# Graph attention: edge projections, segment softmax sums, layer norms, linear layers

A Trainium2 kernel in raw Bass, and a series of changes to it. Each change is traced through the code, then its result is given.

Each of the five engines runs its own program inside one `nc.Block`, and semaphores alone order them. A first part counts edges per bin with `mask` and `count`, and Vector turns the counts into a destination row for each edge in `place_i`. A block loop then transposes edge rows on TensorE, projects them to values and scores, biases them on Vector into `row`, and scatters them by GpSimd into the DRAM table `binned_rows`. A step loop reads the binned rows back, builds one-hot matrices in `hot`, takes exponentials on ScalarE, and adds weighted sums into `acc`; a last loop over batches does the norms and linear layers. All matmul output goes through the eight banks of `ps`, which ScalarE and Vector read under semaphore waits.

## The inputs

The reference program's inputs, by name, type and shape:

~~~text
x: float32 [6250, 256]
src: int32 [100000]
dst: int32 [100000]
edge_attr_256: float32 [100000, 256]
L0_gnn_W_v2e: float32 [256, 256]
L0_gnn_b_v2e: float32 [256]
L0_gnn_W_K: float32 [256, 256]
L0_gnn_b_K: float32 [256]
L0_gnn_W_V: float32 [256, 256]
L0_gnn_b_V: float32 [256]
L0_gnn_att_r: float32 [1, 8, 32]
L0_gnn_ln0_g: float32 [256]
L0_gnn_ln0_b: float32 [256]
L0_gnn_ln1_g: float32 [256]
L0_gnn_ln1_b: float32 [256]
L0_gnn_W_rff: float32 [256, 256]
L0_gnn_b_rff: float32 [256]
L0_gnn_W_upd: float32 [512, 256]
L0_gnn_b_upd: float32 [256]
~~~

## The kernel

This version passes the check below. Parts that the changes do not touch are left out, as marked.

~~~python
import concourse.bass as bass
from concourse import mybir
from concourse.bass import ds
from contextlib import ExitStack
FP32 = mybir.dt.float32
BF16 = mybir.dt.bfloat16
I16 = mybir.dt.int16
I32 = mybir.dt.int32
ALU = mybir.AluOpType
ACT = mybir.ActivationFunctionType
AX = mybir.AxisListType
P = 128
D = 256
KC = D // P
H = 8
C = D // H
EPS = 1e-5
SLOPE = 0.2
DENOM_MIN = 1e-16
SPAN = 30.0
FAR = -float(2 ** 100)
T = 4
BLOCK = T * P
VA = D + H
ROW = VA + 1
BANK = 512
def gnn_kernel(nc, x, src, edge, W_v2e, b_v2e, W_K, b_K, W_V, b_V, att_r, ln0_g, ln0_b, ln1_g,
# ... lines 28 to 43 left out
    rows = nc.dram_tensor("binned_rows", (n_row, ROW), FP32).ap()
# ... lines 45 to 49 left out
    with ctx:
        def sb(name, shape, dt=FP32):
            return ctx.enter_context(nc.sbuf_tensor(name, shape, dt))
        def sem(name):
            return ctx.enter_context(nc.semaphore(name))
# ... lines 55 to 58 left out
        w_upd = sb("w_upd", [P, 2 * KC, D])
        b_in = sb("b_in", [P, KC])
        b_in_rows = sb("b_in_rows", [KC, P])
        att = sb("att", [P, D])
# ... lines 63 to 99 left out
        ends_i = sb("ends_i", [P, 8], I32)
        mid = sb("mid", [P, 1])
        steps_c = sb("steps_c", [P, 1])
        steps_in = sb("steps_in", [P, 1])
# ... lines 104 to 112 left out
        def take(*shape):
            n = 1
            for k in shape:
                n *= k
            free[0] += n
            assert free[0] <= 12544
            v = late[:, free[0] - n:free[0]]
            names = "abc"[:len(shape)]
            if len(shape) == 1:
                return v
            return v.rearrange(f"p ({' '.join(names)}) -> p {' '.join(names)}",
                               **{m: k for m, k in zip(names, shape)})
        e_in = take(2, T * D)
        e_t = take(2, KC, BLOCK)
        x_t = take(2, KC, BLOCK)
        row = take(2, T, ROW)
        free[0] = 0
        y = take(batch, D)
        z = take(batch, D)
        xr_slot = take(batch, D)
        y_t = take(batch * KC, P)
        xr_t = take(batch * KC, P)
        res = take(batch, D)
        den = sb("den", [P, batch, H])
        rec = sb("rec", [P, batch, H])
        stats = sb("stats", [P, batch, 6])
        mv = sb("mv", [P, batch, 2])
        sd = sb("sd", [P, batch])
        rstd = sb("rstd", [P, batch])
        at = sb("at", [P, 2, T], I32)
        fill = row[:, 0, :, :].rearrange("p t d -> p (t d)")
        hi = sb("hi", [P, T, H])
        lo = sb("lo", [P, T, H])
        ext = sb("ext", [P, 2 * H])
        ext_all = sb("ext_all", [P, 2 * H])
        span = sb("span", [P, H])
        span1 = sb("span1", [P, 1])
        wide = sb("wide", [P, 1], I32)
        shift = sb("shift", [P, n_bin + 1, H])
        meta = sb("meta", [P, T, H + 1])
        seg_m = sb("seg_m", [P, T])
        outside = sb("outside", [P, T, P], BF16)
        spread = sb("spread", [P, H, P])
        seg_max = sb("seg_max", [P, H])
        pause = sb("pause", [P, 2])
        seg_r = sb("seg_r", [P, 2, T])
        off = sb("off", [P, 2, T, H])
        wv = sb("wv", [P, 2, T, VA])
        ps = ctx.enter_context(nc.psum_tensor("ps", [P, 8, BANK], FP32))
        params_in = sem("params_in")
        wk_in = sem("wk_in")
        src_in = sem("src_in")
        consts = sem("consts")
        folded = sem("folded")
        v_link = sem("v_link")
        src_cast = sem("src_cast")
        src_turned = sem("src_turned")
        masks_made = sem("masks_made")
        counted = sem("counted")
        totals_up = sem("totals_up")
        tot_c_up, tot_c_down = sem("tot_c_up"), sem("tot_c_down")
        ends_up = sem("ends_up")
        steps_down, steps_up = sem("steps_down"), sem("steps_up")
        passed_down, passed_up = sem("passed_down"), sem("passed_up")
        tables = sem("tables")
        filled, fill_set = sem("filled"), sem("fill_set")
        e_here = [sem("e_here0"), sem("e_here1")]
        e_turned, e_t_here = sem("e_turned"), sem("e_t_here")
        x_up, x_t_here = sem("x_up"), sem("x_t_here")
        va_up, va_taken = sem("va_up"), sem("va_taken")
        row_ready = sem("row_ready")
        v_score = sem("v_score")
        row_meta = sem("row_meta")
        sent = [sem("sent0"), sem("sent1")]
        ext_ready, ext_reduced, wide_known = sem("ext_ready"), sem("ext_reduced"), sem("wide_known")
        meta_in, meta_used = sem("meta_in"), sem("meta_used")
        v_max, outside_made, spread_made = sem("v_max"), sem("outside_made"), sem("spread_made")
        scores_up = sem("scores_up")
# ... lines 191 to 197 left out
        acc_clear = sem("acc_clear")
        b_in_turned, b_in_here = sem("b_in_turned"), sem("b_in_here")
        consts_made, runs_made, puts_made = sem("consts_made"), sem("runs_made"), sem("puts_made")
        normed = [sem(f"normed{n}") for n in range(3)]
        affine = [sem(f"affine{n}") for n in range(2)]
# ... lines 203 to 215 left out
        def every(v):
            return v.rearrange("(o n) -> o n", o=1).broadcast_to([P, v.shape[0]])
        with nc.Block() as block:
            @block.sync
            def _(sp):
# ... lines 221 to 231 left out
                def load_block(of, u):
                    sp.dma_start(e_in[:, u, :], of).then_inc(e_here[u], 16)
# ... lines 234 to 245 left out
                sp.wait_ge(filled, 16)
                sp.wait_ge(tables, 1)
                sp.wait_ge(wide_known, 1)
                far = sp.value_load(wide[0:1, 0:1], min_val=0, max_val=1)
# ... lines 250 to 254 left out
                def load_step(i, u):
                    g = sp.value_load(group_of_i[0:1, ds(i, 1)], min_val=0, max_val=n_block - 1)
                    sp.dma_start(loaded[:, u, :, :].rearrange("p t d -> p (t d)"), rows_g[g])\
                      .then_inc(loaded_in[u], 16)
# ... lines 259 to 264 left out
                def batch_rows(t, k):
                    return t[0:(n_bin - 1) * P, :].rearrange("(b p) d -> p b d", p=P)[:, ds(k * batch, batch), :]
# ... lines 267 to 279 left out
                sp.nop().then_inc(xr_here, 16)
                sp.wait_ge(normed[2], n_batch)
                sp.dma_start(out[k * batch * P:full, :].rearrange("(b p) d -> p b d", p=P),
                             res[:, 0:batch - 1, :]).then_inc(res_sent, 16)
                sp.dma_start(out[full:n_seg, :], res[0:short, batch - 1, :]).then_inc(res_sent, 16)
                sp.wait_ge(res_sent, 16 * (n_batch + 1))
            @block.gpsimd
            def _(pool):
                pool.iota(col[:, :], [[1, P]], base=0, channel_multiplier=0,
                          allow_small_or_imprecise_dtypes=True).then_inc(consts, 1)
                pool.iota(diff[:, :], [[1, P]], base=0, channel_multiplier=-1,
                          allow_small_or_imprecise_dtypes=True).then_inc(consts, 1)
                pool.iota(step_no[:, :], [[1, n_step]], base=0, channel_multiplier=0,
                          allow_small_or_imprecise_dtypes=True).then_inc(consts, 1)
                pool.memset(ones[:, :], 1.0).then_inc(consts, 1)
                pool.memset(eps[:, :], EPS).then_inc(consts, 1)
                pool.memset(fill, float(P * (n_bin + 1))).then_inc(fill_set, 1)
                pool.wait_ge(fill_set, 1)
                pool.dma_start(rows[n_edge:n_row, :].rearrange("(p t) d -> p (t d)", t=T),
                               fill[0:(n_row - n_edge) // T, :]).then_inc(filled, 16)
                pool.wait_ge(filled, 16)
                pool.wait_ge(tables, 1)
                bound = pool.to_reg(n_row - 1)
                with pool.Fori(0, n_block // 2) as t:
                    for u in range(2):
                        pool.wait_ge(sent[u], 16 * T * t)
                        pool.tensor_copy(at[:, u, :], place_i[:, ds((2 * t + u) * T, T)])\
                            .then_inc(row_meta, 1)
                        pool.tensor_copy(row[:, u, :, VA:ROW],
                                         seg_f[:, ds(2 * t + u, 1), :].rearrange("p o t -> p t o"))\
                            .then_inc(row_meta, 1)
                        pool.wait_ge(row_ready, 2 * t + u + 1)
                        pool.wait_ge(row_meta, 4 * t + 2 * u + 2)
                        pool.wait_ge(tables, 1)
                        for j in range(T):
                            pool.indirect_dma_start(
                                rows, bass.IndirectOffsetOnAxis(ap=at[:, u, j:j + 1], axis=0),
                                row[:, u, j, :], None, bounds_check=bound, oob_is_err=False)\
                                .then_inc(sent[u], 16)
                pool.wait_ge(ext_ready, 1)
                pool.partition_all_reduce(ext_all[:, :], ext[:, :], P, bass.bass_isa.ReduceOp.max)\
                    .then_inc(ext_reduced, 1)
                pool.memset(acc[:, :, :], 0.0).then_inc(acc_clear, 1)
                with pool.Fori(0, n_step // 4) as q:
                    for u in range(4):
                        i, v = 4 * q + u, u % 2
                        pool.wait_ge(sums_up, 4 * q + (u + 1))
                        pool.wait_ge(loaded_in[u], 16 * q + 16)
                        pool.tensor_tensor(seg_r[:, v, :], loaded[:, u, :, VA],
                                           first_seg[:, ds(i, 1)].to_broadcast([P, T]), ALU.subtract)\
                            .then_inc(seg_r_made, 1)
                        pool.wait_ge(seg_r_made, 4 * q + (u + 1))
                        pool.wait_ge(tables, 1)
                        for j in range(T):
                            last = pool.tensor_scalar(hot[:, v, j, :], col[:, :], seg_r[:, v, j:j + 1], None,
                                                      ALU.is_equal)
                        last.then_inc(hot_made, 1)
                with pool.Fori(0, n_batch) as k:
                    for n, (to, gain, bias) in enumerate(((y, g0, c0), (z, g1, c1))):
                        pool.wait_ge(normed[n], k + 1)
                        pool.tensor_tensor(to, to, gain[:, :].unsqueeze(1).to_broadcast([P, batch, D]),
                                           ALU.mult).then_inc(p_link, 1)
                        pool.wait_ge(p_link, 2 * k + (n + 1))
                        pool.tensor_tensor(to, to, bias[:, :].unsqueeze(1).to_broadcast([P, batch, D]),
                                           ALU.add).then_inc(affine[n], 1)
            @block.scalar
            def _(act):
                act.dma_start(w_k[:, :, :], W_K.rearrange("(k p) n -> p k n", p=P)).then_inc(wk_in, 16)
                act.dma_start(att[:, :], every(att_r.rearrange("a h c -> (a h c)"))).then_inc(wk_in, 16)
                act.dma_start(b_k[:, :], every(b_K)).then_inc(wk_in, 16)
                act.dma_start(b_in_rows[:, :], b_v2e.rearrange("(k p) -> k p", p=P)).then_inc(wk_in, 16)
                act.wait_ge(b_in_turned, 1)
                act.activation(b_in[:, :], ps[:, 3, 0:KC], ACT.Copy).then_inc(b_in_here, 1)
                for b in range(n_bin):
                    act.wait_ge(masks_made, b + 1)
                    if b >= 2:
                        act.wait_ge(counted, b - 1)
                    act.activation(spare[:, b % 2, :], mask[:, b, :], ACT.Copy, accum_out=count[:, b:b + 1])\
                       .then_inc(counted, 1)
                def take_edges(i, v, n):
                    act.wait_ge(e_turned, n + 1)
                    act.wait_ge(x_up, n + 1)
                    for k in range(KC):
                        last = act.activation(e_t[:, v, k, :], ps[:, k, :], ACT.Copy)
                    last.then_inc(e_t_here, 1)
                def take_hidden(i, v, n):
                    act.wait_ge(x_up, n + 3)
                    act.wait_ge(va_up, n + 1)
                    for k in range(KC):
                        last = act.activation(x_t[:, v, k, :], ps[:, 2 + k, :], ACT.Relu,
                                              bias=b_in[:, k:k + 1])
                    last.then_inc(x_t_here, 1)
                act.wait_ge(b_in_here, 1)
                take_edges(0, 0, 0)
                with act.Fori(0, n_block // 2 - 1) as t:
                    for u in range(2):
                        take_edges(None, 1 - u, 2 * t + (u + 1))
                        take_hidden(None, u, 2 * t + u)
                take_edges(n_block - 1, 1, n_block - 1)
                take_hidden(n_block - 2, 0, n_block - 2)
                take_hidden(n_block - 1, 1, n_block - 1)
                def turned_hot(n, v):
                    act.wait_ge(hot_turned, n + 1)
                    act.wait_ge(shift_up, n + 1)
                    act.activation(hot_t[:, v, :, :], ps[:, v, :].rearrange("p (t e) -> p t e", t=T),
                                   ACT.Copy).then_inc(hot_t_here, 1)
                def exps(n, v):
                    act.wait_ge(off_made, n + 1)
                    act.wait_ge(sums_up, n + 1)
                    act.activation(wv[:, v, :, D:VA], off[:, v, :, :], ACT.Exp).then_inc(exp_made, 1)
                with act.Fori(0, n_step // 4) as q:
                    for u in range(4):
                        turned_hot(4 * q + u, u % 2)
                        if u:
                            exps(4 * q + (u - 1), (u - 1) % 2)
                    exps(4 * q + 3, 1)
                def root(n):
                    act.wait_ge(var_ready, n + 1)
                    act.activation(sd[:, :], mv[:, :, 1], ACT.Sqrt, bias=eps[:, 0:1]).then_inc(root_made, 1)
                def take_turned(to, n):
                    act.wait_ge(turned5, n + 1)
                    act.activation(to, ps[:, 0:4, :].rearrange("p a n -> p (a n)")[:, 0:batch * KC * P]
                                   .rearrange("p (a n) -> p a n", n=P), ACT.Copy).then_inc(turned5_here, 1)
                with act.Fori(0, n_batch) as k:
                    root(3 * k)
                    take_turned(xr_t, 3 * k)
                    take_turned(y_t, 3 * k + 1)
                    root(3 * k + 1)
                    act.wait_ge(affine[1], k + 1)
                    act.activation(z, z, ACT.Relu).then_inc(z_ready, 1)
                    take_turned(y_t, 3 * k + 2)
                    root(3 * k + 2)
            @block.tensor
            def _(pe):
                pe.nop().then_inc(x_up, 2)
                pe.nop().then_inc(va_up, 2)
                pe.nop().then_inc(sums_up, 2)
                pe.nop().then_inc(shift_up, 2)
                pe.wait_ge(consts_made, 1)
                pe.wait_ge(src_cast, 1)
                for s in range(2):
                    for j in range(T):
                        last = pe.transpose(
                            ps[:, s, j * half:(j + 1) * half],
                            src_f[0:half, s, :].rearrange("b (p t) -> b t p", t=T)[:, j, :],
                            ident[0:half, 0:half])
                last.then_inc(src_turned, 1)
                pe.wait_ge(wk_in, 64)
                pe.transpose(ps[:, 3, 0:KC], b_in_rows[:, :], ident[0:KC, 0:KC]).then_inc(b_in_turned, 1)
                pe.wait_ge(counted, n_bin)
                pe.wait_ge(b_in_here, 1)
                pe.matmul(ps[:, 2, 0:n_bin], before[:, :], count[:, :], start=True, stop=True)
                pe.matmul(ps[:, 2, 64:64 + n_bin], ones[:, :], count[:, :], start=True, stop=True)
                pe.matmul(ps[0:n_bin, 2, 128:129], count[:, :], ones[:, 0:1], start=True, stop=True)\
                  .then_inc(totals_up, 1)
                nb = n_bin
                pe.wait_ge(tot_c_down, 1)
                pe.matmul(ps[0:nb, 3, 16:17], upto[0:nb, 0:nb], tot_c[0:nb, :], start=True, stop=True)
                pe.matmul(ps[0:nb, 3, 17:18], before[0:nb, 0:nb], tot_c[0:nb, :], start=True, stop=True)\
                  .then_inc(ends_up, 1)
                pe.wait_ge(steps_down, 1)
                pe.matmul(ps[0:nb, 3, 32:33], upto[0:nb, 0:nb], steps_c[0:nb, :], start=True, stop=True)\
                  .then_inc(steps_up, 1)
                pe.wait_ge(passed_down, 1)
                pe.matmul(ps[:, 0, 0:n_step], ones[0:nb, :], passed[0:nb, :], start=True, stop=True)
                pe.matmul(ps[:, 1, 0:n_step], mid_w[0:nb, :], passed[0:nb, :], start=True, stop=True)\
                  .then_inc(passed_up, 1)
                pe.wait_ge(tables, 1)
                pe.wait_ge(params_in, 16 * (len(params) + len(rows_of)))
                def turn(u, here, n):
                    pe.wait_ge(e_here[u], here)
                    pe.wait_ge(e_t_here, n)
                    for k in range(KC):
                        for j in range(T):
                            at_ = j * D + k * P
                            last = pe.transpose(ps[:, k, j * P:(j + 1) * P], e_in[:, u, at_:at_ + P],
                                                ident[:, :])
                    last.then_inc(e_turned, 1)
                def hidden(u, n):
                    pe.wait_ge(e_t_here, n + 1)
                    pe.wait_ge(x_t_here, n)
                    for m in range(KC):
                        for k in range(KC):
                            last = pe.matmul(ps[:, 2 + m, :], w_in[:, k, m * P:(m + 1) * P], e_t[:, u, k, :],
                                             start=(k == 0), stop=(k == KC - 1))
                    last.then_inc(x_up, 1)
                def values(u, n):
                    pe.wait_ge(x_t_here, n + 1)
                    pe.wait_ge(va_taken, n)
                    for j in range(T):
                        for k in range(KC):
                            last = pe.matmul(ps[:, 4 + j, 0:VA], x_t[:, u, k, j * P:(j + 1) * P], w_va[:, k, :],
                                             start=(k == 0), stop=(k == KC - 1))
                    last.then_inc(va_up, 1)
# ... lines 474 to 500 left out
                def turn_hot(n, v):
                    pe.wait_ge(hot_made, n + 1)
                    pe.wait_ge(hot_t_here, n)
                    for j in range(T):
                        last = pe.transpose(ps[:, v, j * P:(j + 1) * P], hot[:, v, j, :], ident[:, :])
                    last.then_inc(hot_turned, 1)
                def edge_shifts(n, v, i):
                    b = pe.value_load(bin_of_i[0:1, ds(i, 1)], min_val=0, max_val=n_bin)
                    pe.wait_ge(hot_t_here, n + 1)
                    pe.wait_ge(v_off, n + 1)
                    for j in range(T):
                        last = pe.matmul(ps[:, 2 + v, j * H:(j + 1) * H], hot_t[:, v, j, :], shift[:, b, :],
                                         start=True, stop=True)
                    last.then_inc(shift_up, 1)
                def sums(n, v):
                    pe.wait_ge(wv_made, n + 1)
                    pe.wait_ge(sums_added, n + 1)
                    for j in range(T):
                        last = pe.matmul(ps[:, 4 + v, 0:VA], hot[:, v, j, :], wv[:, v, j, :],
                                         start=(j == 0), stop=(j == T - 1))
                    last.then_inc(sums_up, 1)
# ... lines 522 to 528 left out
                def turn_rows(of, n):
                    pe.wait_ge(turned5_here, n)
                    for b in range(batch):
                        for k in range(KC):
                            a = (b * KC + k) * P
                            last = pe.transpose(ps[:, a // BANK, a % BANK:a % BANK + P],
                                                of[:, b, k * P:(k + 1) * P], ident[:, :])
                    last.then_inc(turned5, 1)
                def product(terms, n):
                    pe.wait_ge(banks5_free, n + 1)
                    for b in range(batch):
                        a = b * D
                        for m, (left, w, c) in enumerate(terms):
                            last = pe.matmul(ps[:, 4 + a // BANK, a % BANK:a % BANK + D],
                                             left[:, b * KC + c % KC, :], w[:, c, :],
                                             start=(m == 0), stop=(m == len(terms) - 1))
                    last.then_inc(product_up, 1)
# ... lines 546 to 560 left out
            def _(vec):
                done = [0]
                def link(ins):
                    done[0] += 1
                    ins.then_inc(v_link, 1)
                    vec.wait_ge(v_link, done[0])
# ... lines 567 to 578 left out
                vec.tensor_tensor(fold[:, 0:KC, :], w_k[:, :, :],
                                  att[:, :].unsqueeze(1).to_broadcast([P, KC, D]), ALU.mult)
                link(vec.tensor_tensor(fold[:, KC, :], b_k[:, :], att[:, :], ALU.mult))
                for k in range(KC):
                    vec.tensor_reduce(w_va[:, k, D:VA], fold[:, k, :].rearrange("p (h c) -> p h c", h=H),
# ... lines 584 to 587 left out
                for s in range(2):
                    last = vec.tensor_copy(seg_f[:, s * half:(s + 1) * half, :],
                                           ps[:, s, 0:T * half].rearrange("p (t b) -> p b t", t=T))
                link(last)
                link(vec.memset(seg_f[0:repeated // T, n_block - 1, :], float(P * (n_bin + 1))))
                link(vec.tensor_copy(seg_i[:, :], seg_f[:, :, :].rearrange("p b t -> p (b t)")))
                link(vec.tensor_scalar(bin_i[:, :], seg_i[:, :], P.bit_length() - 1, None,
                                       ALU.logical_shift_right))
                link(vec.tensor_copy(bin_h[:, :], bin_i[:, :]))
                for b in range(n_bin):
                    vec.tensor_scalar(mask[:, b, :], bin_h[:, :], float(b), None, ALU.is_equal)\
                       .then_inc(masks_made, 1)
                vec.wait_ge(totals_up, 1)
                vec.tensor_copy(tot_c[0:n_bin, :], ps[0:n_bin, 2, 128:129]).then_inc(tot_c_down, 1)
                link(vec.tensor_copy(total[:, :], ps[:, 2, 64:64 + n_bin]))
                link(vec.tensor_tensor_scan(upto_bin[:, :], total[:, :], total[:, :], 0.0, ALU.add, ALU.bypass))
                link(vec.tensor_tensor(start_at[:, :], upto_bin[:, :], total[:, :], ALU.subtract))
                link(vec.tensor_tensor(start_at[:, :], start_at[:, :], ps[:, 2, 0:n_bin], ALU.add))
                nb = n_bin
                vec.wait_ge(ends_up, 1)
                vec.tensor_scalar(ends_i[0:nb, 0:1], ps[0:nb, 3, 16:17], float(BLOCK - 1), None, ALU.add)
                vec.tensor_copy(ends_i[0:nb, 1:2], ps[0:nb, 3, 17:18])
                link(vec.tensor_copy(ends_i[0:nb, 2:3], ps[0:nb, 3, 16:17]))
                lb = BLOCK.bit_length() - 1
                vec.tensor_scalar(ends_i[0:nb, 4:6], ends_i[0:nb, 0:2], lb, None, ALU.logical_shift_right)
                link(vec.tensor_scalar(ends_i[0:nb, 6:7], ends_i[0:nb, 2:3], BLOCK - 1, None, ALU.bitwise_and))
                link(vec.tensor_copy(ends[0:nb, 0:3], ends_i[0:nb, 4:7]))
                vec.tensor_tensor(steps_c[0:nb, :], ends[0:nb, 0:1], ends[0:nb, 1:2], ALU.subtract)\
                   .then_inc(steps_down, 1)
                link(vec.tensor_scalar(mid[0:nb, :], ends[0:nb, 2:3], 1.0, None, ALU.min))
                vec.tensor_scalar(mid_w[0:nb, :], ones[0:nb, :], mid[0:nb, 0:1], None, ALU.mult)
                vec.wait_ge(steps_up, 1)
                link(vec.tensor_copy(steps_in[0:nb, :], ps[0:nb, 3, 32:33]))
                vec.tensor_scalar(passed[0:nb, :], step_no[0:nb, :], steps_in[0:nb, 0:1], None, ALU.is_ge)\
                   .then_inc(passed_down, 1)
                runs = [ps[:, 4:6, :].rearrange("p a n -> p (a n)")[:, 0:n_tile],
                        ps[:, 6:8, :].rearrange("p a n -> p (a n)")[:, 0:n_tile]]
                def put(b):
                    vec.wait_ge(runs_made, b + 1)
                    vec.wait_ge(puts_made, b)
                    vec.copy_predicated(place[:, :], mask[:, b, :], runs[b % 2]).then_inc(puts_made, 1)
                for b in range(n_bin):
                    if b >= 2:
                        vec.wait_ge(puts_made, b - 1)
                    vec.tensor_tensor_scan(runs[b % 2], mask[:, b, :], mask[:, b, :], start_at[:, b:b + 1],
                                           ALU.add, ALU.bypass).then_inc(runs_made, 1)
                    if b:
                        put(b - 1)
                put(n_bin - 1)
                vec.wait_ge(puts_made, n_bin)
                vec.tensor_scalar(place_i[:, :], place[:, :], -1.0, None, ALU.add)
                vec.wait_ge(passed_up, 1)
                vec.tensor_copy(bin_of[:, :], ps[:, 0, 0:n_step])
                link(vec.tensor_tensor(group_of[:, :], step_no[:, :], ps[:, 1, 0:n_step], ALU.subtract))
                vec.tensor_scalar(first_seg[:, :], bin_of[:, :], float(P), None, ALU.mult)
                vec.tensor_copy(bin_of_i[:, :], bin_of[:, :])
                vec.tensor_scalar(group_of_i[:, :], group_of[:, :], float(n_block - 1), 0.0, ALU.min, ALU.max)\
                   .then_inc(tables, 1)
                vec.memset(hi[:, :, :], -3.0e38)
                vec.memset(lo[:, :, :], 3.0e38).then_inc(v_score, 1)
                vec.wait_ge(filled, 16)
                vec.wait_ge(folded, 1)
                vec.wait_ge(params_in, 16 * (len(params) + len(rows_of)))
                with vec.Fori(0, n_block // 2) as t:
                    for u in range(2):
                        vec.wait_ge(va_up, 2 * t + (u + 3))
                        vec.wait_ge(sent[u], 16 * T * t)
                        vec.tensor_tensor(row[:, u, :, 0:VA], ps[:, 4:8, 0:VA],
                                          b_va[:, :].unsqueeze(1).to_broadcast([P, T, VA]), ALU.add)\
                           .then_inc(va_taken, 1)
                        vec.wait_ge(va_taken, 2 * t + (u + 1))
                        s = row[:, u, :, D:VA]
                        vec.scalar_tensor_tensor(s, s, SLOPE, s, ALU.mult, ALU.max).then_inc(row_ready, 1)
                        vec.wait_ge(row_ready, 2 * t + (u + 1))
                        vec.wait_ge(v_score, 2 * t + (u + 1))
                        vec.tensor_tensor(hi[:, :, :], hi[:, :, :], s, ALU.max)
                        vec.tensor_tensor(lo[:, :, :], lo[:, :, :], s, ALU.min).then_inc(v_score, 1)
                vec.wait_ge(v_score, n_block + 1)
                vec.tensor_reduce(ext[:, 0:H], hi[:, :, :].rearrange("p t h -> p h t"), AX.X, ALU.max)
                link(vec.tensor_reduce(ext[:, H:2 * H], lo[:, :, :].rearrange("p t h -> p h t"), AX.X, ALU.min))
                vec.tensor_scalar(ext[:, H:2 * H], ext[:, H:2 * H], -1.0, None, ALU.mult).then_inc(ext_ready, 1)
                vec.wait_ge(ext_reduced, 1)
                vec.tensor_copy(shift[:, :, :], ext_all[:, 0:H].unsqueeze(1).to_broadcast([P, n_bin + 1, H]))
                link(vec.tensor_tensor(span[:, :], ext_all[:, 0:H], ext_all[:, H:2 * H], ALU.add))
                link(vec.tensor_reduce(span1[:, :], span[:, :], AX.X, ALU.max))
                vec.tensor_scalar(wide[:, :], span1[:, :], SPAN, None, ALU.is_gt).then_inc(wide_known, 1)
                vec.wait_ge(wide_known, 1)
                far = vec.value_load(wide[0:1, 0:1], min_val=0, max_val=1)
                with vec.If(far > 0):
                    vec.memset(shift[:, :, :], FAR).then_inc(v_max, 1)
                    with vec.Fori(0, n_step) as i:
# ... lines 679 to 700 left out
                        vec.nop().then_inc(meta_used, 1)
                vec.memset(mid[:, :], 1.0).then_inc(shifts_known, 1)
                def offsets(n, u):
                    v = u % 2
                    vec.wait_ge(shift_up, n + 3)
                    vec.tensor_tensor(off[:, v, :, :], loaded[:, u, :, D:VA],
                                      ps[:, 2 + v, 0:T * H].rearrange("p (t h) -> p t h", t=T), ALU.subtract)\
                       .then_inc(v_off, 1)
                    vec.wait_ge(v_off, n + 3)
                    vec.tensor_scalar(off[:, v, :, :], off[:, v, :, :], 0.0, None, ALU.min).then_inc(off_made, 1)
                def weigh(n, u):
                    v = u % 2
                    vec.wait_ge(exp_made, n + 1)
                    vec.tensor_tensor(
                        wv[:, v, :, 0:D].rearrange("p t (h c) -> p t h c", h=H),
                        loaded[:, u, :, 0:D].rearrange("p t (h c) -> p t h c", h=H),
                        wv[:, v, :, D:VA].unsqueeze(3).to_broadcast([P, T, H, C]), ALU.mult)\
                       .then_inc(wv_made, 1)
                def add_sums(n, u, i):
                    v = u % 2
                    b = vec.value_load(bin_of_i[0:1, ds(i, 1)], min_val=0, max_val=n_bin)
                    vec.wait_ge(sums_up, n + 3)
                    vec.wait_ge(sums_added, n + 2)
                    vec.tensor_tensor(acc[:, b, :], acc[:, b, :], ps[:, 4 + v, 0:VA], ALU.add)\
                       .then_inc(sums_added, 1)
                vec.wait_ge(acc_clear, 1)
                with vec.Fori(0, n_step // 4) as q:
                    for u in range(4):
                        offsets(4 * q + u, u)
                        if u:
                            weigh(4 * q + (u - 1), u - 1)
                        if u > 1:
                            add_sums(4 * q + (u - 2), u - 2, 4 * q + (u - 2))
                    weigh(4 * q + 3, 3)
                    add_sums(4 * q + 2, 2, 4 * q + 2)
                    add_sums(4 * q + 3, 3, 4 * q + 3)
                vec.wait_ge(sums_added, n_step + 2)
                LINKS = 24
                with vec.Fori(0, n_batch) as k:
                    at_ = [0]
                    def link5(ins):
                        at_[0] += 1
                        ins.then_inc(v_link5, 1)
                        vec.wait_ge(v_link5, LINKS * k + at_[0])
                    def norm(to, of, n, done_):
                        for b in range(batch):
                            last = vec.bn_stats(stats[:, b, :], of[:, b, :])
                        link5(last)
                        vec.wait_ge(tables, 1)
                        for b in range(batch):
                            last = vec.bn_aggr(mv[:, b, :], stats[:, b, :])
                        last.then_inc(var_ready, 1)
                        vec.wait_ge(root_made, 3 * k + (n + 1))
                        link5(vec.reciprocal(rstd[:, :], sd[:, :]))
                        for b in range(batch):
                            last = vec.tensor_scalar(to[:, b, :], of[:, b, :], mv[:, b, 0:1], rstd[:, b:b + 1],
                                                     ALU.subtract, ALU.mult)
                        last.then_inc(done_, 1)
                    s = acc[:, ds(k * batch, batch), :]
                    link5(vec.tensor_scalar(den[:, :, :], s[:, :, D:VA], DENOM_MIN, None, ALU.max))
                    link5(vec.reciprocal(rec[:, :, :], den[:, :, :]))
                    link5(vec.tensor_tensor(y.rearrange("p b (h c) -> p b h c", h=H),
                                            s[:, :, 0:D].rearrange("p b (h c) -> p b h c", h=H),
                                            rec[:, :, :].unsqueeze(3).to_broadcast([P, batch, H, C]), ALU.mult))
                    link5(vec.tensor_tensor(y, y, att[:, :].unsqueeze(1).to_broadcast([P, batch, D]), ALU.add))
                    norm(y, y, 0, normed[0])
                    up = ps[:, 4:8, :].rearrange("p a n -> p (a n)")[:, 0:batch * D].rearrange(
                        "p (b n) -> p b n", n=D)
                    def bias_relu_add(to, bias, rest, n):
                        vec.wait_ge(product_up, 2 * k + (n + 1))
                        vec.tensor_tensor(to, up, bias[:, :].unsqueeze(1).to_broadcast([P, batch, D]), ALU.add)\
                           .then_inc(banks5_free, 1)
                        vec.wait_ge(banks5_free, 2 * k + (n + 2))
                        link5(vec.scalar_tensor_tensor(to, to, 0.0, rest, ALU.max, ALU.add))
                    bias_relu_add(z, brff, y, 0)
                    norm(z, z, 1, normed[1])
                    vec.wait_ge(res_sent, 16 * k)
                    bias_relu_add(res, bupd, xr_slot, 1)
                    norm(res, res, 2, normed[2])
                    while at_[0] < LINKS:
                        at_[0] += 1
                        vec.nop().then_inc(v_link5, 1)
_INS = ["x", "src", "edge_attr_256", "L0_gnn_W_v2e", "L0_gnn_b_v2e", "L0_gnn_W_K", "L0_gnn_b_K",
        "L0_gnn_W_V", "L0_gnn_b_V", "L0_gnn_att_r", "L0_gnn_ln0_g", "L0_gnn_ln0_b", "L0_gnn_ln1_g",
        "L0_gnn_ln1_b", "L0_gnn_W_rff", "L0_gnn_b_rff", "L0_gnn_W_upd", "L0_gnn_b_upd"]
def kernel(**inputs):
# ... lines 787 to 791 left out
    for name in _INS:
        a = np.ascontiguousarray(inputs[name])
        arrays[f"in_{name}"] = a
        args.append(nc.dram_tensor(f"in_{name}", a.shape, mybir.dt.from_np(a.dtype), kind="ExternalInput").ap())
    args.append(nc.dram_tensor("out_0", inputs["x"].shape, FP32, kind="ExternalOutput").ap())
# ... lines 797 to 800 left out
~~~

## The check

Each version is built for the chip and then run in the instruction-level simulator with its race detector on. The run must end, and the outputs must be finite and agree with the reference within bounds. A version can fail by a data race (a PSUM bank conflict among them), a semaphore race, a deadlock, NaN or inf, wrong values, a read of memory that it has not written, or a refusal by the build. The simulator fills memory that was never written with NaN and refuses most reads of bytes that still belong to an earlier tile.

## Change 1, to the kernel above

~~~diff
--- before.py
+++ after.py
@@ -154,7 +154,6 @@
         outside = sb("outside", [P, T, P], BF16)
         spread = sb("spread", [P, H, P])
         seg_max = sb("seg_max", [P, H])
-        pause = sb("pause", [P, 2])
         seg_r = sb("seg_r", [P, 2, T])
         off = sb("off", [P, 2, T, H])
         wv = sb("wv", [P, 2, T, VA])
@@ -310,7 +309,6 @@
                             .then_inc(row_meta, 1)
                         pool.wait_ge(row_ready, 2 * t + u + 1)
                         pool.wait_ge(row_meta, 4 * t + 2 * u + 2)
-                        pool.wait_ge(tables, 1)
                         for j in range(T):
                             pool.indirect_dma_start(
                                 rows, bass.IndirectOffsetOnAxis(ap=at[:, u, j:j + 1], axis=0),
@@ -329,7 +327,6 @@
                                            first_seg[:, ds(i, 1)].to_broadcast([P, T]), ALU.subtract)\
                             .then_inc(seg_r_made, 1)
                         pool.wait_ge(seg_r_made, 4 * q + (u + 1))
-                        pool.wait_ge(tables, 1)
                         for j in range(T):
                             last = pool.tensor_scalar(hot[:, v, j, :], col[:, :], seg_r[:, v, j:j + 1], None,
                                                       ALU.is_equal)
@@ -634,7 +631,7 @@
                     if b:
                         put(b - 1)
                 put(n_bin - 1)
-                vec.wait_ge(puts_made, n_bin)
+                link(vec.memset(mid[:, :], 0.0))
                 vec.tensor_scalar(place_i[:, :], place[:, :], -1.0, None, ALU.add)
                 vec.wait_ge(passed_up, 1)
                 vec.tensor_copy(bin_of[:, :], ps[:, 0, 0:n_step])
@@ -746,7 +743,6 @@
                         for b in range(batch):
                             last = vec.bn_stats(stats[:, b, :], of[:, b, :])
                         link5(last)
-                        vec.wait_ge(tables, 1)
                         for b in range(batch):
                             last = vec.bn_aggr(mv[:, b, :], stats[:, b, :])
                         last.then_inc(var_ready, 1)
~~~

The change deletes `pause` and three in-loop waits on `tables`, and replaces Vector's wait on `puts_made` before `place_i` with a linked memset of `mid`. Two things are to be checked: whether the last `copy_predicated` into `place` is ordered before the `tensor_scalar` that reads `place`, and whether all that the removed waits on `tables` guarded is ordered by the waits that remain.

`put(b)` issues one `copy_predicated` into `place` per bin, and the last follows `vec.wait_ge(puts_made, b)` with `b` at `n_bin - 1`, so the earlier ones are complete. Between the last and the `tensor_scalar` that reads `place` stands `link(vec.memset(mid[:, :], 0.0))`, a Vector op whose completion `link` awaits on `v_link`. The Trainium skill, page "PSUM — Partial Sum Buffer", says that VectorE's queue is strict FIFO and that an increment attached to an engine op fires at its completion, so the wait for the memset's increment covers the last `copy_predicated` too. `place` is final when read. `mid_w` took its scalar from `mid` before the linked copy into `steps_in`, so the memset leaves it unchanged.

`tables` rises with the write of `group_of_i`. GpSimd passes `pool.wait_ge(tables, 1)` before `bound = pool.to_reg(n_row - 1)`, ahead of both loops, so its in-loop waits asked for a count already seen. The scatter's operands keep `row_ready` and `row_meta`; `seg_r` keeps `seg_r_made` at `4 * q + (u + 1)`. In `norm`, `bn_aggr` reads `stats`, and `link5(last)` awaits the last `bn_stats`. Every operand stays ordered.

Verdict: it passes the check.

Result: the version passed the check.

## Change 2, to the kernel above

~~~diff
--- before.py
+++ after.py
@@ -369,7 +369,6 @@
                         last = act.activation(x_t[:, v, k, :], ps[:, 2 + k, :], ACT.Relu,
                                               bias=b_in[:, k:k + 1])
                     last.then_inc(x_t_here, 1)
-                act.wait_ge(b_in_here, 1)
                 take_edges(0, 0, 0)
                 with act.Fori(0, n_block // 2 - 1) as t:
                     for u in range(2):
@@ -427,7 +426,6 @@
                 pe.wait_ge(wk_in, 64)
                 pe.transpose(ps[:, 3, 0:KC], b_in_rows[:, :], ident[0:KC, 0:KC]).then_inc(b_in_turned, 1)
                 pe.wait_ge(counted, n_bin)
-                pe.wait_ge(b_in_here, 1)
                 pe.matmul(ps[:, 2, 0:n_bin], before[:, :], count[:, :], start=True, stop=True)
                 pe.matmul(ps[:, 2, 64:64 + n_bin], ones[:, :], count[:, :], start=True, stop=True)
                 pe.matmul(ps[0:n_bin, 2, 128:129], count[:, :], ones[:, 0:1], start=True, stop=True)\
~~~

The change removes two waits on `b_in_here`: ScalarE's before the first `take_edges`, and TensorE's before the matmuls over `count`. Two things are to be checked: whether the write of `b_in` has landed before `take_hidden` reads it as a bias, and whether ScalarE's read of `ps[:, 3, 0:KC]` is ordered before TensorE's next matmuls into that bank.

ScalarE's first ACTIVATE copies `ps[:, 3, 0:KC]` into `b_in`; behind it come `n_bin` counting ACTIVATEs, each with `.then_inc(counted, 1)`. The Trainium skill, page "PSUM — Partial Sum Buffer", says that ScalarE's queue is strict FIFO and that an increment attached to an engine op fires at its completion. So `counted` at `n_bin` lies behind the copy. The first `take_hidden` has `n` = 0 and opens with `act.wait_ge(x_up, n + 3)`. `pe.nop().then_inc(x_up, 2)` gives 2; the third comes from the last matmul of `hidden`, which stands below `pe.wait_ge(counted, n_bin)` in TensorE's program. `b_in` has landed before a Relu reads it.

The read of bank 3 is that same copy. After `pe.wait_ge(counted, n_bin)`, the three matmuls over `count` write bank 2 only. Bank 3 is written next at `ps[0:nb, 3, 16:17]`, below that wait and also below `pe.wait_ge(tot_c_down, 1)`. ScalarE has finished with bank 3 by then.

Verdict: it passes the check.

Result: the version passed the check.

## Change 3, on top of change 1

~~~diff
--- before.py
+++ after.py
@@ -353,6 +353,9 @@
                         act.wait_ge(counted, b - 1)
                     act.activation(spare[:, b % 2, :], mask[:, b, :], ACT.Copy, accum_out=count[:, b:b + 1])\
                        .then_inc(counted, 1)
+                act.wait_ge(b_in_turned, 1)
+                act.activation(b_in[:, :], ps[:, 3, 0:KC], ACT.Copy).then_inc(b_in_here, 1)
+                act.wait_ge(b_in_here, 1)
                 def take_edges(i, v, n):
                     act.wait_ge(e_turned, n + 1)
                     act.wait_ge(x_up, n + 1)
@@ -366,7 +369,6 @@
                         last = act.activation(x_t[:, v, k, :], ps[:, 2 + k, :], ACT.Relu,
                                               bias=b_in[:, k:k + 1])
                     last.then_inc(x_t_here, 1)
-                act.wait_ge(b_in_here, 1)
                 take_edges(0, 0, 0)
                 with act.Fori(0, n_block // 2 - 1) as t:
                     for u in range(2):
@@ -631,7 +633,7 @@
                     if b:
                         put(b - 1)
                 put(n_bin - 1)
-                link(vec.memset(mid[:, :], 0.0))
+                vec.wait_ge(puts_made, n_bin)
                 vec.tensor_scalar(place_i[:, :], place[:, :], -1.0, None, ALU.add)
                 vec.wait_ge(passed_up, 1)
                 vec.tensor_copy(bin_of[:, :], ps[:, 0, 0:n_step])
~~~

The change adds a second copy of `ps[:, 3, 0:KC]` into `b_in` after the `counted` loop, moves the wait on `b_in_here` behind it, and restores Vector's wait on `puts_made`. Two things are to be checked: whether the added read of bank 3 is ordered against TensorE's matmuls into that bank, and whether the second write of `b_in` is ordered before `take_hidden` reads it.

The added `act.activation(b_in[:, :], ps[:, 3, 0:KC], ACT.Copy)` stands behind all `n_bin` counting ACTIVATEs, and its `act.wait_ge(b_in_turned, 1)` was met for the first copy. On TensorE, `pe.wait_ge(counted, n_bin)` covers ScalarE only through the last counting ACTIVATE. `pe.wait_ge(b_in_here, 1)` is met by the first copy, since two copies bring that semaphore to 2. TensorE then writes bank 2, Vector copies `tot_c` after `totals_up` and raises `tot_c_down`, and `pe.matmul(ps[0:nb, 3, 16:17], ...)` writes bank 3. Nothing holds that write back until the second copy has read the bank. Columns 16 and `0:KC` differ, but both touch the quadrant of partitions 0-31; the Trainium skill, page "PSUM — Partial Sum Buffer", counts this as a collision even at disjoint columns.

`act.wait_ge(b_in_here, 1)` asks for 1 of 2, so it does not cover the second write of `b_in`. `take_edges(0, 0, 0)` follows in ScalarE's strict FIFO, `hidden` awaits its `e_t_here`, and `take_hidden` awaits `x_up` from `hidden`. `b_in` is ordered; bank 3 is raced.

Verdict: it fails with a data race.

Result: the version failed with a data race.

~~~text
PsumBankConflict: PSUM bank conflict (core 0): PE WRITE(ps) and the earlier Activation READ(ps) both use PSUM bank 3, partitions 0-31, and nothing orders them: the earlier instruction is Activation instruction #55 and engine PE is only synchronized with Activation instructions through #54. Two engines may not access one 2048-byte PSUM bank within the same 32-partition quadrant at the same time, reads included and whether or not their bytes overlap (here partitions 0-127 on Activation and 0-48 on PE): the bank is one single-ported RAM per partition and the hardware does not arbitrate. On trn2 the NEFF runs to completion and NRT reports TRAINIUM_NC_ERROR_TYPE_PSUM_COLLISION (NRT_EXEC_COMPLETED_WITH_ERR, code 1004), a colliding read can return corrupted data and a colliding Activation or DVE write is mostly dropped; measured for every pairing of a PE write, an Activation read or write and a DVE read or write in one block, clean across quadrants and across banks. Order the two with a semaphore wait, or put them on different banks. (neuron-cc's scheduler fences such pairs, in a pass concourse does not run; Tile serializes the accesses to each PSUM bank.)
[cut]
~~~

## Change 4, on top of change 1

~~~diff
--- before.py
+++ after.py
@@ -424,7 +424,6 @@
                 pe.wait_ge(wk_in, 64)
                 pe.transpose(ps[:, 3, 0:KC], b_in_rows[:, :], ident[0:KC, 0:KC]).then_inc(b_in_turned, 1)
                 pe.wait_ge(counted, n_bin)
-                pe.wait_ge(b_in_here, 1)
                 pe.matmul(ps[:, 2, 0:n_bin], before[:, :], count[:, :], start=True, stop=True)
                 pe.matmul(ps[:, 2, 64:64 + n_bin], ones[:, :], count[:, :], start=True, stop=True)
                 pe.matmul(ps[0:n_bin, 2, 128:129], count[:, :], ones[:, 0:1], start=True, stop=True)\
@@ -631,7 +630,7 @@
                     if b:
                         put(b - 1)
                 put(n_bin - 1)
-                link(vec.memset(mid[:, :], 0.0))
+                vec.wait_ge(puts_made, n_bin)
                 vec.tensor_scalar(place_i[:, :], place[:, :], -1.0, None, ALU.add)
                 vec.wait_ge(passed_up, 1)
                 vec.tensor_copy(bin_of[:, :], ps[:, 0, 0:n_step])
~~~

The change removes TensorE's wait on `b_in_here` before the matmuls over `count`, and puts Vector's wait on `puts_made` back in place of the linked memset of `mid`. Two things are to be checked: whether the last `copy_predicated` into `place` is ordered before `place_i` is computed, and whether ScalarE's read of `ps[:, 3, 0:KC]` is ordered before TensorE's next matmuls into bank 3.

The loop over bins calls `put(b - 1)` for `n_bin - 1` bins, and `put(n_bin - 1)` follows, so `n_bin` `copy_predicated` ops write `place`. Each carries `.then_inc(puts_made, 1)`, which fires when the op completes. `vec.wait_ge(puts_made, n_bin)` stands directly before the `tensor_scalar` that computes `place_i`, and it needs all `n_bin` increments. Every write of `place` is therefore complete before the read. The memset that goes stood after `mid_w` had taken its scalar from `mid`, so `mid_w` keeps its value.

ScalarE's copy of `ps[:, 3, 0:KC]` into `b_in` is its first ACTIVATE. The `n_bin` counting ACTIVATEs stand behind it in a strict FIFO queue, each raising `counted` by 1 on completion. `pe.wait_ge(counted, n_bin)` remains, so TensorE proceeds only after the last of them, and hence after the copy. The three matmuls over `count` go to bank 2. The next write of bank 3, `ps[0:nb, 3, 16:17]`, stands below them and below `pe.wait_ge(tot_c_down, 1)`. The read of bank 3 precedes it.

Verdict: it passes the check.

Result: the version passed the check.

## Change 5, on top of change 4

~~~diff
--- before.py
+++ after.py
@@ -424,6 +424,7 @@
                 pe.wait_ge(wk_in, 64)
                 pe.transpose(ps[:, 3, 0:KC], b_in_rows[:, :], ident[0:KC, 0:KC]).then_inc(b_in_turned, 1)
                 pe.wait_ge(counted, n_bin)
+                pe.wait_ge(b_in_here, 1)
                 pe.matmul(ps[:, 2, 0:n_bin], before[:, :], count[:, :], start=True, stop=True)
                 pe.matmul(ps[:, 2, 64:64 + n_bin], ones[:, :], count[:, :], start=True, stop=True)
                 pe.matmul(ps[0:n_bin, 2, 128:129], count[:, :], ones[:, 0:1], start=True, stop=True)\
~~~

The change adds a TensorE wait for `b_in_here` to reach 1, between the wait on `counted` and the matmuls over `count`. Two things are to be checked: whether ScalarE's increment of `b_in_here` depends on nothing that TensorE issues after this wait, and whether ScalarE's read of `ps[:, 3, 0:KC]` is ordered before TensorE's later matmuls into bank 3.

ScalarE's program opens with four `act.dma_start` calls, each adding 16 to `wk_in`, then `act.wait_ge(b_in_turned, 1)`, then the copy with `.then_inc(b_in_here, 1)`. `b_in_turned` comes from `pe.transpose(ps[:, 3, 0:KC], b_in_rows[:, :], ident[0:KC, 0:KC])`. TensorE issues that transpose after `pe.wait_ge(wk_in, 64)`, which 4 × 16 satisfies, and above both `pe.wait_ge(counted, n_bin)` and the new wait. The copy waits for nothing else. Its one increment, against a wait for 1, arrives without any TensorE instruction below the wait, so no circle forms.

That increment is attached to the copy itself and fires when the copy completes, its read of `ps[:, 3, 0:KC]` included. TensorE passes `pe.wait_ge(b_in_here, 1)` only then. The three matmuls over `count` write bank 2, and the writes of bank 3 at columns `16:17`, `17:18` and `32:33` all stand further down. ScalarE's access to bank 3 is over before TensorE writes that bank again.

Verdict: it passes the check.

Result: the version passed the check.
